# A change to a kernel

A Trainium2 kernel in raw Bass. Each change is traced through the code before it is run; then its result is given, and at the end why.

## The inputs

From the reference program:

~~~python
kernel_name = 'mk_adaln_d2_jaxref_r8_0af8b9'
~~~

The reference program's inputs, by name, type and shape:

~~~text
L0_attn_x: float32 [4, 1024, 128]
L0_attn_qkv_w: float32 [128, 384]
L0_attn_qkv_b: float32 [384]
L0_attn_out_w: float32 [128, 128]
L0_attn_out_b: float32 [128]
L0_attn_proj: float32 [16, 8, 64]
L0_ffn_Wr: float32 [128, 64]
L0_ffn_br: float32 [64]
L0_ffn_Wup: float32 [64, 128, 32]
L0_ffn_bup: float32 [64, 32]
L0_ffn_Wgate: float32 [64, 128, 32]
L0_ffn_bgate: float32 [64, 32]
L0_ffn_Wdown: float32 [64, 32, 128]
L0_ffn_bdown: float32 [64, 128]
L0_c: float32 [4, 128]
L0_wmod: float32 [128, 768]
L1_attn_W_qkv: float32 [384, 128]
L1_attn_W_out: float32 [128, 128]
L1_attn_b_out: float32 [128]
L1_ffn_w_gate: float32 [352, 128]
L1_ffn_w_up: float32 [352, 128]
L1_ffn_w_down: float32 [128, 352]
L1_c: float32 [4, 128]
L1_wmod: float32 [128, 768]
~~~

## The kernel

This version passes the check below. Parts that the changes do not touch are left out, as marked.

~~~python
from contextlib import ExitStack
import concourse.bass as bass
from concourse import mybir
F32 = mybir.dt.float32
F16 = mybir.dt.float16
BF16 = mybir.dt.bfloat16
U32 = mybir.dt.uint32
ALU = mybir.AluOpType
ACT = mybir.ActivationFunctionType
AX = mybir.AxisListType
ds = bass.ds
P = 128
NB = 4
L = 1024
T = NB * L
# ... lines 16 to 19 left out
E, HH = 64, 32
GS, NG = 64, T // 64
BUDGET = NG * 16
EBLK = E * HH // P
FS = 32768.0
LN_EPS = 1e-5
FIRST = 1
I_FF = 352
# ... lines 28 to 30 left out
    def __init__(self, eng, sem, turn=None, per=0, first=0):
        self.eng, self.sem, self.turn, self.per, self.n, self.first = eng, sem, turn, per, 0, first
# ... lines 33 to 50 left out
    step(nc.vector.tensor_reduce(mx, blocks(src), AX.X, ALU.max, apply_absolute_value=True))
# ... lines 52 to 54 left out
    return nc.vector.scalar_tensor_tensor(blocks(w["xn"][:, 0:n]), blocks(src), 1.0 - 2.0 ** -24,
                                          by_block(w["rc"][:, 0:n // 16]), ALU.mult, ALU.mult)
# ... lines 57 to 61 left out
    xn, m = w["xn"][:, 0:n], w["m"][:, 0:n]
# ... lines 63 to 67 left out
    xn = w["xn"][:, 0:n]
# ... lines 69 to 75 left out
def program(nc, x, qkv_w, qkv_b, out_w, out_b, proj, Wr, br, Wup, bup, Wgate, bgate, Wdown, bdown,
            c0, wmod0, W_qkv1, W_out1, b_out1, w_gate, w_up, w_down, c1, wmod1, out):
    hidden = nc.dram_tensor("hidden", (P, T // ST, EBLK // 2 * 3, ST), F32, kind="Internal").ap()
# ... lines 79 to 81 left out
    with ctx:
        def sb(name, shape, dt=F32):
            return ctx.enter_context(nc.sbuf_tensor(name, shape, dt))
        def scoped(stage):
# ... lines 86 to 98 left out
            def sem(name):
                taken.append(stage.enter_context(nc.semaphore(name)))
                return taken[-1]
            stage.callback(clear)
            return sem, stand
        banks = ctx.enter_context(nc.psum_tensor("bank", [P, 8, ST], F32))
        bank = [banks[:, i, :] for i in range(8)]
        XT = sb("XT", [P, T])
        Hhi, Hlo = sb("Hhi", [P, T], F16), sb("Hlo", [P, T], F16)
        ident = sb("ident", [P, P])
# ... lines 109 to 141 left out
        with ExitStack() as tmp:
            sem, stand = scoped(tmp)
            def tb(name, shape, dt=F32):
                return tmp.enter_context(nc.sbuf_tensor("prep_" + name, shape, dt))
# ... lines 146 to 150 left out
            sq = [tb(f"sq{i}", [P, ST]) for i in range(2)]
            rs, hf = ([tb(f"{n}{i}", [P, ST]) for i in range(4)] for n in ("rs", "hf"))
# ... lines 153 to 166 left out
            with nc.allow_non_contiguous_dma("small transposed weights"), nc.Block() as block:
                @block.sync
                def _(sp):
                    def load(which, dst, src):
                        sp.dma_start(dst, src).then_inc(s_[which], 16)
                        n_load[which] += 16
# ... lines 173 to 293 left out
                        nc.vector.tensor_tensor(xn[u][:], cen[u % 3], rs[u % 4][:], ALU.mult).then_inc(s_["xn"], 1)
# ... lines 295 to 335 left out
        SORTED_RUN = L // 2
# ... lines 337 to 346 left out
        def compare_exchange(dst, src, size, flip):
# ... lines 348 to 350 left out
            first, second = a[:, :, 0:m], a[:, :, m:size]
# ... lines 352 to 356 left out
        def sort_local(dve, a, stepped, base, pads, scores_in, first, last):
            held = HELD if a == 2 else None
            own = slice(a * SORTED_RUN, (a + 1) * SORTED_RUN)
# ... lines 360 to 367 left out
        class Router:
            def __init__(self, tag, tmp, sem):
                def tb(name, shape):
                    return tmp.enter_context(nc.sbuf_tensor(f"{tag}_{name}", shape, F32))
# ... lines 372 to 429 left out
                nc.vector.tensor_tensor(self.xn[:], self.xn[:], self.rs[:], ALU.mult).then_inc(self.s["xn"], 1)
# ... lines 431 to 433 left out
            def h_low(self, dve, s, u):
                own = slice(s * ST, (s + 1) * ST)
                dve.wait_ge(*self.done(u, "hi"))
                dve.wait_ge(*self.done(u, "h"))
                nc.vector.tensor_tensor(Hlo[:, own], self.hf[:], Hhi[:, own], ALU.subtract).then_inc(self.s["lo"], 1)
# ... lines 439 to 461 left out
        def causal_attention():
            NCH, NU = T // P, T // ST
            with ExitStack() as tmp:
                sem, stand = scoped(tmp)
                def tb(name, shape):
                    return tmp.enter_context(nc.sbuf_tensor("att_" + name, shape, F32))
# ... lines 468 to 478 left out
                pads = [sorting[:, i * SORTED_RUN:(i + 1) * SORTED_RUN] for i in range(2)]
# ... lines 480 to 493 left out
                rt = Router("att_rt", tmp, sem)
# ... lines 495 to 498 left out
                SORTS = {}
                for a, counts in enumerate(([6, 6, 6, 6, 6, 5, 5, 5], [8, 8, 8, 7, 7, 7], [7, 6, 6, 6])):
                    first = 0
# ... lines 502 to 505 left out
                MERGES = {26: (0, 5), 27: (5, 5)}
                stand(dma=list(s_load.values()))
                with nc.allow_non_contiguous_dma("small transposed weights"), nc.Block() as block:
                    @block.sync
                    def _(sp):
                        def load(which, dst, src):
                            sp.dma_start(dst, src).then_inc(s_load[which], 16)
                            n_load[which] += 16
# ... lines 514 to 545 left out
                    def _(pe):
# ... lines 547 to 656 left out
                        def chunk(t):
# ... lines 658 to 673 left out
                            if ph == 3:
                                if s + 1 < NU:
                                    pe.wait_ge(s_["vd"], FIRST + s + 2)
                                if s > 0:
                                    pe.wait_ge(*rt.logits_taken(s - 1))
# ... lines 679 to 804 left out
                    def _(dve):
                        def values(s):
# ... lines 807 to 811 left out
                            nc.vector.scalar_tensor_tensor(
                                v1[:, s % 2, :, :, 0:HD], psM.rearrange("p (c h e) -> p c h e", h=NH, e=HD), 1.0 / WS,
                                bv[:].rearrange("p (h e) -> p h e", e=HD).unsqueeze(1).to_broadcast([P, 4, NH, HD]),
                                ALU.mult, ALU.add).then_inc(s_["vd"], 1)
# ... lines 816 to 831 left out
                        def divide(t):
# ... lines 833 to 835 left out
                            nc.vector.tensor_scalar(den[:], res[:, :, HD], 1e-6, None, ALU.add).then_inc(s_["den"], 1)
# ... lines 837 to 842 left out
                        def add_x(s):
                            cols = slice(s * ST, (s + 1) * ST)
                            dve.wait_ge(s_["yd"], FIRST + s + 1)
                            nc.vector.tensor_tensor(XT[:, cols], XT[:, cols], yt[:], ALU.add).then_inc(s_["xu"], 1)
                        def sort(t, part):
                            if t in SORTS:
                                a, first, n = SORTS[t]
# ... lines 850 to 852 left out
                            if t in MERGES:
                                first, n = MERGES[t]
# ... lines 855 to 910 left out
                        def chunk(t):
# ... lines 912 to 932 left out
                            if ph == 2:
# ... lines 934 to 937 left out
                                if s > 0:
                                    rt.less_maximum(dve, psM, s - 1)
                            if ph == 3 and s > 0:
                                rt.take_scores(dve, psX[0], s - 1, s - 1)
                            weights(t)
                        values(0)
                        for t in range(NCH):
# ... lines 945 to 955 stand in the diff
            psC, psV = bank[7], bank[6]
            s_W, s_hh, s_dn = ([sem(f"ex_{n}{j}") for j in range(4)] for n in ("W", "hh", "dn"))
            s_pg = [[sem(f"ex_pg{i}{part}") for part in "ab"] for i in range(2)]
            s_pp = sem("ex_pp")
            s_D, s_dd, s_rec, s_y, s_x = (sem("ex_" + n) for n in ("D", "dd", "rec", "y", "x"))
            s_cen, s_sq, s_var, s_ln, s_rs, s_xn, s_h, s_hi, s_lo = (
                sem("ex_" + n) for n in ("cen", "sq", "var", "ln", "rs", "xn", "h", "hi", "lo"))
            def upto(eng, s, n):
                if not isinstance(n, int) or n > 0:
                    eng.wait_ge(s, FIRST + n)
            def tiles(eng, tile):
                tile(0, 0, 0, None)
                route_done(eng, 1)
                with eng.Fori(0, NB - 1) as r:
# ... lines 970 to 993 stand in the diff
                        for part in range(2):
                            pool.wait_ge(s_pg[j % 2][part], 16 + 16 * (t * 2 + j // 2 + 1))
                            u, g = (pg[j % 2][:, 3 * part + i, :] for i in (1, 2))
                            nc.gpsimd.tensor_tensor(u, u, g, ALU.mult).then_inc(s_pp, 1)
            def on_pe(pe):
# ... lines 999 to 1003 left out
                def variance(t):
                    upto(pe, s_sq, t + 1)
                    nc.tensor.matmul(psV[:, :], mean_w[:], sq[:], start=True, stop=True).then_inc(s_var, 1)
                def tile(t, j, b, before):
# ... lines 1008 to 1010 left out
                    for k in range(EBLK + AHEAD):
# ... lines 1012 to 1024 left out
                        if k >= AHEAD:
                            n = k - AHEAD
                            upto(pe, s_hh[n % 4], t * 4 + n // 4 + 1)
                            nc.tensor.matmul(psY[j][:, :], Wd[:, n, :], hh[n % 4][:], start=False,
                                             stop=n == EBLK - 1).then_inc(s_dn[n % 4], 1)
# ... lines 1030 to 1039 left out
            def on_act(act):
                def normal(t, b):
                    upto(act, s_cen, t + 1)
                    nc.scalar.activation(sq[:], psC[:, :], ACT.Square).then_inc(s_sq, 1)
                    upto(act, s_var, t + 1)
                    nc.scalar.activation(rs[:], psV[:, :], ACT.Ln, bias=eps_ln[:]).then_inc(s_ln, 1)
                    upto(act, s_ln, t + 1)
                    nc.scalar.activation(rs[:], rs[:], ACT.Exp, scale=-0.5).then_inc(s_rs, 1)
                    upto(act, s_xn, t + 1)
                    act.nop(nofuse=True)
                    nc.scalar.activation(Hhi[:, ds(t * ST, ST)], xn[:], ACT.Identity,
                                         bias=mod[:, 1, 0, ds(b, 1)],
                                         scale=mod[:, 1, 1, ds(b, 1)]).then_inc(s_hi, 1)
# ... lines 1053 to 1058 left out
            def on_dve(dve):
                def normalise(t, b):
                    upto(dve, s_rs, t + 1)
                    upto(dve, s_hi, t)
                    nc.vector.tensor_tensor(xn[:], psC[:, :], rs[:], ALU.mult).then_inc(s_xn, 1)
                    upto(dve, s_xn, t + 1)
                    upto(dve, s_lo, t)
                    nc.vector.tensor_scalar(hf[:], xn[:], mod[:, 1, 1, ds(b, 1)], mod[:, 1, 0, ds(b, 1)],
                                            ALU.mult, ALU.add).then_inc(s_h, 1)
                def h_low(t):
                    own = ds(t * ST, ST)
                    upto(dve, s_hi, t + 1)
                    upto(dve, s_h, t + 1)
                    nc.vector.tensor_tensor(Hlo[:, own], hf[:], Hhi[:, own], ALU.subtract).then_inc(s_lo, 1)
                def tile(t, j, b, before):
                    cols = ds(t * ST, ST)
                    for k in range(EBLK):
                        four, i = k // 4, k % 4
                        if i in (0, 2):
                            dve.wait_ge(s_pg[four % 2][i // 2], 16 + 16 * (t * 2 + four // 2 + 1))
# ... lines 1079 to 1088 left out
                        if k in (2, 4, 6, 8):
                            part = slice((k // 2 - 1) * P, k // 2 * P)
                            upto(dve, s_dd, t + 1)
                            nc.vector.reciprocal(rec[1][:, part], rec[0][:, part]).then_inc(s_rec, 1)
# ... lines 1093 to 1096 left out
                        if before is None:
                            beside(dve, k)
                    upto(dve, s_rec, t * 4 + 4)
                    upto(dve, s_dn[3], t * 4 + 4)
                    nc.vector.tensor_tensor(y[:], psY[j][:, :], rec[1][:], ALU.mult).then_inc(s_y, 1)
                    upto(dve, s_y, t + 1)
                    nc.vector.scalar_tensor_tensor(XT[:, cols], y[:], mod[:, 0, 5, ds(b, 1)],
                                                   XT[:, cols], ALU.mult, ALU.add).then_inc(s_x, 1)
# ... lines 1105 to 1111 stand in the diff
            ROUNDS = len(SHIFTS)
            AT_LOCAL, AT_HALF, AT_SWAP = 32, 45, 72
            BY_DVE = AT_SWAP + 10
            IN_ROUNDS, AHEAD = 14, 12
            NU_, NGT, NM, NOFF = 9, 6, 4, 4
            put_off = lambda m: m % 2 == 1
            puts = lambda m: m // 2
            kept = lambda m: m - m // 2
            copies = lambda m: puts(min(m, BY_DVE)) + max(m - BY_DVE, 0)
            slot = lambda m: m % EBLK // 2 * 3 + m % 2
            W = T // 2
            with ExitStack() as tmp:
                sem, stand = scoped(tmp)
                def tb(name, shape, dt=F32):
                    return tmp.enter_context(nc.sbuf_tensor("so_" + name, shape, dt))
                other = tb("other", [P, W])
                gmin = tb("gmin", [P, 32])
                kk, th = tb("kk", [P, 16]), tb("th", [P, 16])
                bits = tb("bits", [P, 8, 16], U32)
                cmp_, cnt = tb("cmp", [P, 16, 32], BF16), tb("cnt", [P, 16], F16)
                ok = tb("ok", [P, 16])
                key = [keys, tb("key1", [P, W])]
# ... lines 1134 to 1140 stand in the diff
                cg, cg16, need = tb("cg", [P, 1]), tb("cg16", [P, 1], F16), tb("need", [P, 1])
                ends, nd = tb("ends", [P, 16], F16), tb("nd", [P, 16])
                below = tb("below", [P, P], F16)
                same_half = tb("same_half", [P, P], F16)
                first_half = tb("first_half", [P, P], F16)
                same_e = tb("same_e", [P, P], F16)
                swap = tb("swap", [P, P], F16)
                ug = tb("ug", [P, NU_ + NGT, ST])
                u, g = [ug[:, i, :] for i in range(NU_)], [ug[:, NU_ + i, :] for i in range(NGT)]
                off = [tb(f"off{i}", [P, 2, ST]) for i in range(NOFF)]
                made = [tb(f"made{i}", [P, ST]) for i in range(NM)]
                psU, psG = bank[1:4], bank[4:7]
                s_U, s_G, s_u, s_g, s_made = (sem(f"so_{n}") for n in ("U", "G", "u", "g", "made"))
                s_store = [sem(f"so_store{i}") for i in range(NM)]
                s_off = [sem(f"so_off{i}") for i in range(NOFF)]
                fhi, flo = tb("fhi", [P, W], F16), tb("flo", [P, W], F16)
# ... lines 1157 to 1164 stand in the diff
                pads = [tb(f"pad{i}", [P, SORTED_RUN]) for i in range(2)]
                s_sort, s_held = sem("so_sort"), sem("so_held")
                def gate_taken(eng, m):
                    if m >= BY_DVE or m >= 0 and put_off(m):
                        eng.wait_ge(s_g, FIRST + copies(m + 1))
                    elif m >= 0:
                        eng.wait_ge(s_made, FIRST + kept(m + 1))
                PIECES = ((0, ST), (ST, W))
                s_P, s_F = sem("so_P"), sem("so_F")
                def choose(dve, i):
                    first, end = PIECES[i]
                    chunks = slice(first // P, end // P)
                    nc.vector.tensor_tensor(other[:, first:end].rearrange("p (c t) -> p c t", t=P),
                                            key[0][:, first:end].rearrange("p (c t) -> p c t", t=P),
                                            nd[:, chunks].unsqueeze(2).to_broadcast([P, (end - first) // P, P]),
                                            ALU.is_le).then_inc(s_le, 1)
                def scores(dve, i):
                    cols = slice(*PIECES[i])
                    dve.wait_ge(s_le, FIRST + i + 1)
                    nc.vector.tensor_tensor(other[:, cols], other[:, cols], from_v[:, cols], ALU.mult).then_inc(s_fd, 1)
                def low_parts(dve, i):
                    cols = slice(*PIECES[i])
                    dve.wait_ge(s_f, FIRST + i + 1)
                    nc.vector.scalar_tensor_tensor(flo[:, cols], other[:, cols], FS, fhi[:, cols], ALU.mult,
                                                   ALU.subtract).then_inc(s_fl, 1)
                def high_parts(act, i):
                    cols = slice(*PIECES[i])
                    act.wait_ge(s_fd, FIRST + i + 1)
                    nc.scalar.activation(fhi[:, cols], other[:, cols], ACT.Identity, scale=FS).then_inc(s_f, 1)
                def to_experts(pe, n):
                    i = 0 if n < 2 else 1
                    pe.wait_ge(s_f, FIRST + i + 1)
                    pe.wait_ge(s_fl, FIRST + i + 1)
# ... lines 1198 to 1208 left out
                def taken(act, n):
                    act.wait_ge(s_P, FIRST + n + 1)
                    nc.scalar.copy(F2[:, n * ST:(n + 1) * ST], bank[6 + n % 2]).then_inc(s_F, 1)
                def beside(eng, k):
                    if eng is nc.vector:
# ... lines 1214 to 1217 left out
                        if k == 7:
                            low_parts(eng, 1)
                    elif k >= EBLK - 4:
                        to_experts(eng, k - EBLK + 6)
                def route_done(eng, what):
                    if eng is nc.sync:
                        for i in range(NM):
# ... lines 1225 to 1234 stand in the diff
                            eng.wait_ge(s_g, FIRST + copies(ITEMS))
                            to_experts(eng, 0)
                            to_experts(eng, 1)
# ... lines 1238 to 1245 stand in the diff
                    @block.gpsimd
                    def _(pool):
                        step = Chain(pool, s_pc, first=FIRST)
                        for m in (below, same_half, first_half, same_e, swap, zero32):
                            step(nc.gpsimd.memset(m[:], 0.0))
                        step(nc.gpsimd.iota(kk[:], pattern=[[1, 16]], base=0, channel_multiplier=0,
# ... lines 1252 to 1254 left out
                        for h, o in ((a, z), (z, a)):
                            step(nc.gpsimd.memset(same_half[h, h], 1.0))
                            step(nc.gpsimd.memset(below[h, h], 1.0))
                            step(nc.gpsimd.affine_select(out=below[h, h], in_=below[h, h], compare_op=ALU.is_gt,
                                                         fill=0.0, base=0, pattern=[[1, E]], channel_multiplier=-1))
                            step(nc.gpsimd.memset(swap[h, o], 1.0))
                            step(nc.gpsimd.affine_select(out=swap[h, o], in_=swap[h, o], compare_op=ALU.is_equal,
                                                         fill=0.0, base=0, pattern=[[-1, E]], channel_multiplier=1))
                            step(nc.gpsimd.memset(same_e[h, :], 1.0))
                            step(nc.gpsimd.affine_select(out=same_e[h, :], in_=same_e[h, :], compare_op=ALU.is_equal,
# ... lines 1265 to 1271 stand in the diff
                            i = kept(m)
                            pool.wait_ge(s_g, FIRST + copies(m + 1))
                            pool.wait_ge(s_store[i % NM], 16 + 16 * (i // NM))
                            nc.gpsimd.tensor_tensor(made[i % NM][:], u[i % NU_][:], g[(i - kept(BY_DVE)) % NGT][:],
                                                    ALU.mult).then_inc(s_made, 1)
                        ex_pool(pool)
                    @block.scalar
                    def _(act):
# ... lines 1280 to 1283 left out
                        for m in range(ITEMS):
                            k, n = m % EBLK, m - BY_DVE
                            act.wait_ge(s_U, FIRST + m + 1)
                            if put_off(m):
                                i = puts(m)
                                act.wait_ge(s_off[i % NOFF], 16 + 16 * (i // NOFF))
                                to_u, to_g = off[i % NOFF][:, 0, :], off[i % NOFF][:, 1, :]
                            else:
                                i = kept(m)
                                if i >= NU_:
                                    act.wait_ge(s_made, FIRST + i - NU_ + 1)
                                to_u, to_g = u[i % NU_], g[(i - kept(BY_DVE)) % NGT]
                            nc.scalar.activation(to_u, psU[m % 3][:, :], ACT.Silu, bias=bu[:, k:k + 1],
                                                 scale=1.0 / WS).then_inc(s_u, 1)
                            if n >= 0 or put_off(m):
                                act.wait_ge(s_G, FIRST + m + 1)
                                act.wait_ge(s_u, FIRST + m + 1)
                                if not put_off(m) and kept(m) - kept(BY_DVE) >= NGT:
# ... lines 1302 to 1311 stand in the diff
                        high_parts(act, 1)
                        for n in range(2, T // ST):
                            taken(act, n)
                        ex_act(act)
                    @block.sync
                    def _(sp):
                        def store(first, last):
                            for m in range(first, last):
                                tile = hidden[:, m // EBLK, :, :]
                                if put_off(m):
                                    i = puts(m)
                                    sp.wait_ge(s_g, FIRST + copies(m + 1))
                                    sp.dma_start(tile[:, slot(m):slot(m) + 2, :], off[i % NOFF][:]).then_inc(
                                        s_off[i % NOFF], 16)
                                else:
# ... lines 1327 to 1336 stand in the diff
                    def _(pe):
                        rt.centre(pe, bank[0], LAST, 0)
                        rt.variance(pe, bank[7], 0)
                        def up_and_gate(first, last):
                            for m in range(first, last):
                                tile, k = m // EBLK, m % EBLK
                                cols, w = slice(tile * ST, tile * ST + ST), slice(k * P, k * P + P)
                                if m > 2:
                                    pe.wait_ge(s_u, FIRST + m - 2)
                                split_mm(nc, psU[m % 3][:, :], Wu[0][:, w], Wu[1][:, w], Hhi[:, cols],
                                         Hlo[:, cols]).then_inc(s_U, 1)
                                gate_taken(pe, m - 3)
                                split_mm(nc, psG[m % 3][:, :], Wg[0][:, w], Wg[1][:, w], Hhi[:, cols],
                                         Hlo[:, cols]).then_inc(s_G, 1)
# ... lines 1351 to 1353 left out
                        at = BY_DVE + AHEAD
                        up_and_gate(2, at)
                        pe.wait_ge(s_pc, FIRST + N_MASKS)
                        pe.wait_ge(*rt.done(0, "td"))
                        for r in range(ROUNDS):
                            pe.wait_ge(s_cnt, FIRST + r + 1)
# ... lines 1360 to 1363 left out
                            at += n
                        pe.wait_ge(s_eq, FIRST + 1)
                        nc.tensor.matmul(bank[0][:, 0:32], ones16[:], gt[:], start=True, stop=True)
                        nc.tensor.matmul(bank[0][:, 32:64], first_half[:], eq[:], start=True, stop=True)
                        nc.tensor.matmul(bank[0][:, 64:96], below[:], eq[:], start=True, stop=True)
                        nc.tensor.matmul(bank[0][:, 96:128], same_half[:], eq[:], start=True, stop=True).then_inc(s_pe, 1)
# ... lines 1370 to 1379 stand in the diff
                        ex_pe(pe)
                    @block.vector
                    def _(dve):
                        def rest(first, last):
                            sort_local(dve, 2, s_held, FIRST - HELD, pads, (), first, last)
                        n = HELD
# ... lines 1386 to 1394 left out
                        def products(n):
                            nonlocal made_n
                            for m in range(made_n, made_n + n):
# ... lines 1398 to 1402 left out
                                dve.wait_ge(s_store[i % NM], 16 + 16 * (i // NM))
                                nc.vector.scalar_tensor_tensor(made[i % NM][:], psG[m % 3][:, :], bg[:, k:k + 1],
                                                               u[i % NU_][:], ALU.add, ALU.mult).then_inc(s_made, 1)
# ... lines 1406 to 1415 left out
                        cur, at = key[0], 0
                        def exchange(size, flip, cols=slice(0, W)):
                            nonlocal cur, at
                            at = 1 - at
# ... lines 1420 to 1434 left out
                        nc.vector.tensor_tensor(key[0][0:E, :], key[1][0:E, :], other[0:E, ::-1], ALU.max)
                        step(nc.vector.tensor_tensor(key[0][E:P, :], key[1][E:P, :], other[E:P, ::-1], ALU.min))
                        cur, at = key[0], 0
                        m = W
                        while m > GS:
# ... lines 1440 to 1446 stand in the diff
                        for r in range(ROUNDS):
                            step(nc.vector.tensor_tensor(th[:].bitcast(U32), lo.bitcast(U32).to_broadcast([P, 16]),
                                                         bits[:, r, :], ALU.bitwise_or))
                            step(nc.vector.tensor_tensor(cmp_[:], G.unsqueeze(1).to_broadcast([P, 16, 32]),
                                                         th[:].unsqueeze(2).to_broadcast([P, 16, 32]), ALU.is_ge))
                            nc.vector.tensor_reduce(cnt[:], cmp_[:], AX.X, ALU.add).then_inc(s_cnt, 1)
# ... lines 1453 to 1460 left out
                        step(nc.vector.tensor_reduce(h01[:], bank[0][:, 0:64], AX.X, ALU.add))
                        step(nc.vector.tensor_tensor_scan(cum[:], bank[0][:, 96:128], zero32[:], 0.0, ALU.add, ALU.add))
                        step(nc.vector.tensor_tensor(cum[:], cum[:], bank[0][:, 96:128], ALU.subtract))
                        step(nc.vector.scalar_tensor_tensor(pre, bank[0][:, 64:96], h01[:], cum[:], ALU.add, ALU.add))
                        step(nc.vector.scalar_tensor_tensor(pre, pre, float(BUDGET), eq[:], ALU.is_lt, ALU.mult))
# ... lines 1466 to 1485 stand in the diff
                        dve.wait_ge(s_ofs, FIRST + 1)
                        nc.vector.tensor_scalar(nd[E:P, :], bank[0][E:P, 176:192], -1.0, need[E:P, :], ALU.mult, ALU.add)
                        nc.vector.tensor_scalar(nd[0:E, 1:16], bank[0][0:E, 176:191], -1.0, need[0:E, :], ALU.mult, ALU.add)
                        step(nc.vector.tensor_scalar(nd[0:E, 0:1], need[0:E, :], 1.0, None, ALU.mult))
                        step(nc.vector.tensor_scalar(nd[:], nd[:], 0.0, None, ALU.max))
                        choose(dve, 0)
# ... lines 1492 to 1495 left out
        def linear_attention(H32):
            EPS = 1e-6
            NT, CH = T // ST, ST // P
            with ExitStack() as tmp:
                sem, stand = scoped(tmp)
                def tb(name, shape):
                    return tmp.enter_context(nc.sbuf_tensor("la_" + name, shape, F32))
# ... lines 1503 to 1507 left out
                at, ot = ([tb(f"{n}{j}", [P, ST]) for j in range(2)] for n in ("at", "ot"))
                sq, rs, xn = (tb(n, [P, ST]) for n in ("sq", "rs", "xn"))
                names = ("one", "kv", "k", "v", "acc", "q", "qd", "kvd", "kT", "kTd", "M", "Md", "nd", "dn", "rd", "at",
                         "t", "ot", "x", "cen", "sq", "var", "ln", "rs", "xn", "h")
                s_ = {n: sem("la_" + n) for n in names}
                psKV, psQ, psA, psN, psS, psT, psC = bank[0:2], bank[2], bank[3], bank[4], bank[5], bank[6], bank[7]
                def upto(eng, name, n):
                    if n > 0:
                        eng.wait_ge(s_[name], FIRST + n)
# ... lines 1517 to 1520 left out
                with nc.Block() as block:
# ... lines 1522 to 1526 left out
                    def _(pe):
# ... lines 1528 to 1548 left out
                        def turned(b):
                            upto(pe, "kvd", b + 1)
                            upto(pe, "dn", 2 * b)
                            nc.tensor.transpose(psS[:, 0:P], kv[b % 2][:, 0:P], ident[:]).then_inc(s_["kT"], 1)
# ... lines 1553 to 1577 left out
                        def variance(t):
# ... lines 1579 to 1581 left out
                            nc.tensor.matmul(psQ, mean_w[:], sq[:], start=True, stop=True).then_inc(s_["var"], 1)
# ... lines 1583 to 1620 left out
                    def _(act):
# ... lines 1622 to 1635 left out
                        def square(t):
                            upto(act, "cen", t + 1)
                            upto(act, "var", t)
                            nc.scalar.activation(sq[:], psC, ACT.Square).then_inc(s_["sq"], 1)
                        def inverse_root(t):
                            upto(act, "var", t + 1)
                            upto(act, "xn", t)
                            nc.scalar.activation(rs[:], psQ, ACT.Ln, bias=eps_ln[:]).then_inc(s_["ln"], 1)
                            upto(act, "ln", t + 1)
                            nc.scalar.activation(rs[:], rs[:], ACT.Exp, scale=-0.5).then_inc(s_["rs"], 1)
# ... lines 1646 to 1678 left out
                    def _(dve):
                        def keys(g):
                            upto(dve, "v", g + 1)
                            upto(dve, "acc", g - 3)
                            nc.vector.tensor_scalar(kt[g % 4][:], psKV[g % 2].rearrange(
                                "p (i a e) -> p i a e", i=2, a=2)[:, :, 0, :], 0.0, WS * EPS, ALU.max,
                                ALU.add).then_inc(s_["k"], 1)
                        def queries(t):
                            upto(dve, "q", t + 1)
                            nc.vector.tensor_scalar(qT[:, t * ST:(t + 1) * ST], psQ, 0.0, WS * EPS, ALU.max,
                                                    ALU.add).then_inc(s_["qd"], 1)
# ... lines 1690 to 1698 left out
                        def divide(t):
# ... lines 1700 to 1706 left out
                            nc.vector.tensor_tensor(at[t % 2][:].rearrange("p (c e) -> p c e", e=P),
                                                    psN.rearrange("p (c e) -> p c e", e=P),
                                                    rd[:].unsqueeze(2).to_broadcast([P, CH, P]),
                                                    ALU.mult).then_inc(s_["at"], 1)
                        def add_x(t):
                            own = slice(t * ST, (t + 1) * ST)
                            upto(dve, "ot", t + 1)
                            nc.vector.tensor_tensor(XT[:, own], XT[:, own], ot[t % 2][:], ALU.add).then_inc(s_["x"], 1)
                        def normalise(t):
                            upto(dve, "rs", t + 1)
                            upto(dve, "h", t)
                            nc.vector.tensor_tensor(xn[:], psC, rs[:], ALU.mult).then_inc(s_["xn"], 1)
# ... lines 1719 to 1744 left out
        def fp4_network():
            CH = ST // P
            NT = T // ST
            with ExitStack() as tmp:
                sem, stand = scoped(tmp)
                def tb(name, shape, dt=F32):
                    return tmp.enter_context(nc.sbuf_tensor("ff_" + name, shape, dt))
# ... lines 1752 to 1777 left out
                with nc.Block() as block:
                    @block.tensor
                    def _(pe):
# ... lines 1781 to 1798 left out
                        def hidden_back(t, k, ps):
# ... lines 1800 to 1803 left out
                            for c in range(CH):
                                at = c * I_FF + k * P
# ... lines 1806 to 1969 left out
                            nc.gpsimd.tensor_tensor(w["xn"][:], w["xn"][:], w["m"][:], ALU.subtract).then_inc(s_grid, 1)
                            pool.wait_ge(s_grid, FIRST + t + 1)
                            upto(pool, s_T3, t * 3)
                            nc.gpsimd.tensor_tensor(blocks(hq[:]), blocks(w["xn"][:]), by_block(w["sc"][:]),
                                                    ALU.mult).then_inc(s_hq, 1)
# ... lines 1975 to 2007 left out
~~~

## The check

Each version is built for the chip and then run in the instruction-level simulator with its race detector on. The run must end, and the outputs must be finite and agree with the reference within bounds. A version can fail by a data race, a semaphore race, a deadlock, NaN or inf, wrong values, a read of memory that it has not written, or a refusal by the build. The simulator fills memory that was never written with NaN and refuses most reads of bytes that still belong to an earlier tile.

## Change 1, to the kernel above

~~~diff
--- before.py
+++ after.py
@@ -945,11 +945,11 @@
                             chunk(t)
                         divide(NCH - 1)
                         add_x(NU - 1)
-        def experts(sem, ug, spare, route_done, beside):
+        def experts(sem, ug, at, spare, route_done, beside):
             NT, AHEAD, NJ = T // ST, 2, EBLK // 4
-            pg = [ug[:, 6 * i:6 * i + 6, :] for i in range(2)]
+            pg = [ug[:, at[i]:at[i] + 6, :] for i in range(2)]
             parts = (slice(0, 3), slice(3, 6))
-            rec, y = [ug[:, 12, :], ug[:, 13, :]], ug[:, 14, :]
+            rec, y = [ug[:, at[2], :], ug[:, at[3], :]], ug[:, at[4], :]
             hh = spare[4:8]
             sq, rs, xn, hf = spare[0:4]
             psW, psY, psD = bank[0:4], bank[4:6], bank[6]
@@ -970,24 +970,24 @@
                     tile(r * 2 + 1, 1, r, r)
                     tile(r * 2 + 2, 0, r + 1, r)
                 tile(NT - 1, 1, NB - 1, NB - 1)
+            def load(sp, t, j, part):
+                own = parts[part]
+                sp.dma_start(pg[j % 2][:, own, :], hidden[:, ds(t, 1), 6 * j + own.start:6 * j + own.stop, :].rearrange(
+                    "p t k c -> p (t k) c")).then_inc(s_pg[j % 2][part], 16)
             def on_sp(sp):
-                def load(t, j, part):
-                    own = parts[part]
-                    sp.dma_start(pg[j % 2][:, own, :], hidden[:, ds(t, 1), 6 * j + own.start:6 * j + own.stop, :].rearrange(
-                        "p t k c -> p (t k) c")).then_inc(s_pg[j % 2][part], 16)
                 def buffer_used(t, j, part):
                     for i in (2 * part, 2 * part + 1):
                         sp.wait_ge(s_hh[i], FIRST + t * 4 + j + 1)
-                route_done(sp, load)
+                route_done(sp, 0)
                 with sp.Fori(0, NT - 1) as t:
                     for j in range(NJ):
                         for part in range(2):
                             buffer_used(t, j, part)
-                            load(t + (j + 2) // NJ, (j + 2) % NJ, part)
+                            load(sp, t + (j + 2) // NJ, (j + 2) % NJ, part)
                 for j in range(NJ - 2):
                     for part in range(2):
                         buffer_used(NT - 1, j, part)
-                        load(NT - 1, j + 2, part)
+                        load(sp, NT - 1, j + 2, part)
             def on_pool(pool):
                 for t in range(NT):
                     for j in range(NJ):
@@ -1105,7 +1105,7 @@
                 tiles(dve, tile)
                 normalise(NT - 1, NB - 1)
                 h_low(NT - 1)
-            return on_sp, on_pe, on_act, on_dve, on_pool, s_pg[0] + s_pg[1]
+            return on_sp, on_pe, on_act, on_dve, on_pool, load, s_pg[0] + s_pg[1]
         def route():
             ITEMS = T // ST * EBLK
             SHIFTS = (27, 23, 19, 15, 11, 7, 3, 0)
@@ -1134,7 +1134,8 @@
                 gt, eq, sel = tb("gt", [P, 32], F16), tb("eq", [P, 32], F16), tb("sel", [P, 32], F16)
                 h01, ne, lo_s, cum = tb("h01", [P, 1]), tb("ne", [P, 1]), tb("lo", [P, 1]), tb("cum", [P, 32])
                 zero32 = tb("zero32", [P, 32])
-                vv, v = tb("vv", [P, 2]), tb("v", [P, 1])
+                vh, v_1, vr, v = tb("vh", [P, 1]), tb("v_1", [1, E]), tb("vr", [1, P]), tb("v", [P, 1])
+                v_row, v_col = bank[7][0:1, 192:192 + P], bank[7][:, 192 + P:193 + P]
                 from_v = tb("from_v", [P, W])
                 scr = bank[7]
                 G, lo, pre, gm, chosen = (scr[:, 32 * i:32 * i + n] for i, n in enumerate((32, 1, 32, 32, 32)))
@@ -1157,8 +1158,8 @@
                 s_pc, s_dve, s_top = sem("so_pc"), sem("so_dve"), sem("so_top")
                 s_sw, s_cnt, s_tot = sem("so_sw"), sem("so_cnt"), sem("so_tot")
                 s_eq, s_pe, s_sel, s_ne = (sem("so_" + n) for n in ("eq", "pe", "sel", "ne"))
-                s_fl, s_fd, s_vh, s_vo, s_cg, s_cgt, s_ends, s_ofs, s_f, s_le = (
-                    sem("so_" + n) for n in ("fl", "fd", "vh", "vo", "cg", "cgt", "ends", "ofs", "f", "le"))
+                s_fl, s_fd, s_vh, s_vo, s_cg, s_cgt, s_ends, s_ofs, s_f, s_le, s_sorted, s_vr = (
+                    sem("so_" + n) for n in ("fl", "fd", "vh", "vo", "cg", "cgt", "ends", "ofs", "f", "le", "sorted", "vr"))
                 N_MASKS = 22
                 last, LAST = NB - 1, T // ST - 1
                 rt = Router("so_rt", tmp, sem)
@@ -1225,10 +1226,6 @@
                             eng.wait_ge(s_store[i], 16 + 16 * (kept(ITEMS) // NM))
                         for i in range(NOFF):
                             eng.wait_ge(s_off[i], 16 + 16 * (puts(ITEMS) // NOFF))
-                        what(0, 0, 0)
-                        what(0, 0, 1)
-                        what(0, 1, 0)
-                        what(0, 1, 1)
                     elif eng is nc.tensor:
                         if what == 0:
                             eng.wait_ge(s_u, FIRST + ITEMS)
@@ -1238,8 +1235,19 @@
                         eng.wait_ge(s_F, FIRST + (1 if what == 0 else T // ST))
                     elif eng is nc.vector and what == 0:
                         eng.wait_ge(s_made, FIRST + kept(ITEMS))
-                ex_sp, ex_pe, ex_act, ex_dve, ex_pool, s_pg = experts(
-                    sem, ug, [t[:] for t in (rt.sq, rt.rs, rt.xn, pads[0], *made)],
+                        for i in range(NM):
+                            eng.wait_ge(s_store[i], 16 + 16 * (kept(ITEMS) // NM))
+                AT = (1, 7, 13, 14, 0)
+                def first_loads(sp, i):
+                    for j in range(2):
+                        for part in range(2):
+                            slots = range(AT[j] + 3 * part, AT[j] + 3 * part + 3)
+                            if i == max(max(n for n in range(kept(ITEMS)) if n % NU_ == k) if k < NU_ else
+                                        max(n for n in range(kept(BY_DVE), kept(ITEMS))
+                                            if (n - kept(BY_DVE)) % NGT == k - NU_) for k in slots):
+                                ex_load(sp, 0, j, part)
+                ex_sp, ex_pe, ex_act, ex_dve, ex_pool, ex_load, s_pg = experts(
+                    sem, ug, AT, [t[:] for t in (rt.sq, rt.rs, rt.xn, pads[0], *made)],
                     route_done, beside)
                 stand(dma=s_store + s_off + s_pg)
                 with nc.allow_low_precision("counts up to 2048, exact in float16"), nc.Block() as block:
@@ -1265,7 +1273,7 @@
                                                          fill=0.0, base=0, pattern=[[0, 2], [-1, E]],
                                                          channel_multiplier=1))
                         assert step.n == N_MASKS
-                        pool.wait_ge(s_cnt, FIRST + 1)
+                        pool.wait_ge(s_sorted, FIRST + 1)
                         for m in range(BY_DVE, ITEMS):
                             if put_off(m):
                                 continue
@@ -1302,10 +1310,6 @@
                                     act.wait_ge(s_made, FIRST + kept(m) - NGT + 1)
                                 nc.scalar.activation(to_g, psG[m % 3][:, :], ACT.Identity,
                                                      bias=bg[:, k:k + 1]).then_inc(s_g, 1)
-                            if n == AHEAD + IN_ROUNDS - 1:
-                                act.wait_ge(s_vh, FIRST + 1)
-                                act.dma_start(vv[0:E, 1:2], vv[E:P, 0:1]).then_inc(s_vo, 16)
-                                act.dma_start(vv[E:P, 1:2], vv[0:E, 0:1]).then_inc(s_vo, 16)
                         high_parts(act, 0)
                         for n in range(2):
                             taken(act, n)
@@ -1327,10 +1331,16 @@
                                     i = kept(m)
                                     sp.wait_ge(s_made, FIRST + i + 1)
                                     sp.dma_start(tile[:, slot(m), :], made[i % NM][:]).then_inc(s_store[i % NM], 16)
+                                    if first > 0:
+                                        first_loads(sp, i)
                         store(0, AT_SWAP)
                         sp.wait_ge(s_top, FIRST + 1)
                         sp.dma_start(other[0:E, :], key[1][E:P, :]).then_inc(s_sw, 16)
                         sp.dma_start(other[E:P, :], key[1][0:E, :]).then_inc(s_sw, 16)
+                        for i in range(NM):
+                            sp.wait_ge(s_store[i], 16 + 16 * ((kept(EBLK) - i + NM - 1) // NM))
+                        for i in range(NOFF):
+                            sp.wait_ge(s_off[i], 16 + 16 * ((puts(EBLK) - i + NOFF - 1) // NOFF))
                         store(AT_SWAP, ITEMS)
                         ex_sp(sp)
                     @block.tensor
@@ -1370,10 +1380,15 @@
                         up_and_gate(at, at + 1)
                         pe.wait_ge(s_sel, FIRST + 1)
                         nc.tensor.matmul(bank[0][:, 128:160], same_e[:], sel[:], start=True, stop=True).then_inc(s_ne, 1)
-                        up_and_gate(at + 1, at + 7)
+                        pe.wait_ge(s_vh, FIRST + 1)
+                        nc.tensor.transpose(v_row, vh[:], ident[:]).then_inc(s_vo, 1)
+                        up_and_gate(at + 1, at + 2)
+                        pe.wait_ge(s_vr, FIRST + 2)
+                        nc.tensor.transpose(v_col, vr[0:1, :], ident[0:1, 0:1]).then_inc(s_vo, 1)
+                        up_and_gate(at + 2, at + 5)
                         pe.wait_ge(s_cg, FIRST + 1)
                         nc.tensor.matmul(bank[0][:, 160:161], same_e[:], cg16[:], start=True, stop=True).then_inc(s_cgt, 1)
-                        up_and_gate(at + 7, at + 9)
+                        up_and_gate(at + 5, at + 9)
                         pe.wait_ge(s_ends, FIRST + 1)
                         nc.tensor.matmul(bank[0][:, 176:192], swap[:], ends[:], start=True, stop=True).then_inc(s_ofs, 1)
                         up_and_gate(at + 9, ITEMS)
@@ -1440,7 +1455,8 @@
                             exchange(m, False)
                             m //= 2
                         groups = cur[:].rearrange("p (g k) -> p g k", k=GS)
-                        step(nc.vector.memset(lo, 0.0))
+                        nc.vector.memset(lo, 0.0).then_inc(s_sorted, 1)
+                        dve.wait_ge(s_sorted, FIRST + 1)
                         step(nc.vector.tensor_reduce(G, groups, AX.X, ALU.add))
                         step(nc.vector.tensor_reduce(gmin[:], groups, AX.X, ALU.min))
                         dve.wait_ge(s_pc, FIRST + N_MASKS)
@@ -1466,20 +1482,26 @@
                         nc.vector.tensor_tensor(sel[:], pre, gt[:], ALU.add).then_inc(s_sel, 1)
                         step(nc.vector.tensor_tensor(chosen, pre, gt[:], ALU.add))
                         step(nc.vector.scalar_tensor_tensor(gm, chosen, 0.0, gmin[:], ALU.is_equal, ALU.max))
-                        nc.vector.tensor_reduce(vv[:, 0:1], gm, AX.X, ALU.min).then_inc(s_vh, 1)
+                        nc.vector.tensor_reduce(vh[:], gm, AX.X, ALU.min).then_inc(s_vh, 1)
                         dve.wait_ge(s_ne, FIRST + 1)
                         step(nc.vector.tensor_reduce(ne[:], bank[0][:, 128:160], AX.X, ALU.add))
-                        dve.wait_ge(s_vh, FIRST + 1)
-                        dve.wait_ge(s_vo, FIRST + 32)
-                        step(nc.vector.tensor_reduce(v[:], vv[:], AX.X, ALU.min))
+                        dve.wait_ge(s_vo, FIRST + 1)
+                        nc.vector.tensor_copy(v_1[0:1, :], v_row[:, 0:E]).then_inc(s_vr, 1)
+                        dve.wait_ge(s_vr, FIRST + 1)
+                        nc.vector.tensor_tensor(vr[0:1, :].rearrange("p (h e) -> p h e", e=E),
+                                                v_1[0:1, :].unsqueeze(1).to_broadcast([1, 2, E]),
+                                                v_row[:, E:P].unsqueeze(1).to_broadcast([1, 2, E]),
+                                                ALU.min).then_inc(s_vr, 1)
+                        dve.wait_ge(s_vo, FIRST + 2)
+                        step(nc.vector.tensor_copy(v[:], v_col))
                         step(nc.vector.tensor_scalar(key[0][:], RS[:], v[:], None, ALU.is_gt, ALU.add, accum_out=cg[:]))
                         nc.vector.tensor_reduce(cg16[:], cg[:], AX.X, ALU.max).then_inc(s_cg, 1)
                         step(nc.vector.tensor_scalar(key[1][:], RS[:], v[:], None, ALU.is_equal))
+                        step(nc.vector.tensor_tensor_scan(other[:], key[1][:], key[1][:], 0.0, ALU.add, ALU.max))
+                        run = other[:].rearrange("p (c t) -> p c t", t=P)
                         dve.wait_ge(s_cgt, FIRST + 1)
                         step(nc.vector.scalar_tensor_tensor(need[:], ne[:], float(GS), bank[0][:, 160:161], ALU.mult,
                                                             ALU.subtract))
-                        step(nc.vector.tensor_tensor_scan(other[:], key[1][:], key[1][:], 0.0, ALU.add, ALU.max))
-                        run = other[:].rearrange("p (c t) -> p c t", t=P)
                         nc.vector.tensor_reduce(ends[:], run[:, :, P - 1:P], AX.X, ALU.max).then_inc(s_ends, 1)
                         step(nc.vector.tensor_tensor(key[0][:], other[:], key[1][:], ALU.mult))
                         nc.vector.scalar_tensor_tensor(from_v[:], RS[:], v[:], RS[:], ALU.is_ge, ALU.mult)
~~~

### Trace

1. Hunks in order.
- `experts` takes `at`; `pg`, `rec` and `y` are placed in `ug` by `at`.
- `load` moves out of `on_sp` and takes `sp`; `route_done(sp, 0)`.
- `load` is returned.
- `vv` is replaced by `vh`, `v_1 [1,64]`, `vr [1,128]`; `v_row` and `v_col` are bank 7 columns 192:320 and 320.
- New semaphores `s_sorted`, `s_vr`.
- `route_done` for sync drops the four loads.
- The vector branch gains `s_store` waits; `AT` and `first_loads` are new.
- Pool waits on `s_sorted`, not `s_cnt`.
- Act loses the two `vv` DMAs.
- SP calls `first_loads` and waits for tile 0's stores.
- PE gains two transposes, and its item ranges are re-cut.
- DVE: `memset(lo)` increments `s_sorted`; the `v` path is new; the scan moves up.

2. Slots. `AT = (1,7,13,14,0)` gives pg[0] = 1..6, pg[1] = 7..12, rec = 13 and 14, y = 0. That covers 15 slots, exactly `NU_ + NGT` = 9 + 6, with no overlap.

3. Does `first_loads` overwrite a slot still in use, or skip a load? With ST = 512, ITEMS = 8 * 16 = 128, kept(128) = 64 and kept(82) = 41. The last u users are i = 55, 56, 57, 58, 59, 60, 61, 62 for slots 1..8, and 63 for slot 0. The g slot is 9 + (i-41)%6: slot 9 last at 59, 10 at 60, 11 at 61, 12 at 62, 13 at 63, 14 at 58. The loads fire at 57 (slots 1-3), 60 (4-6), 62 (7-9) and 62 (10-12), once each. All four numbers are i of even m above 72, so `store(AT_SWAP, ITEMS)` meets them. Before each, SP has passed `sp.wait_ge(s_made, FIRST + i + 1)`, so the product that last read the slot is complete, and no later Act write targets it.

4. Are the hidden bytes of tile 0 landed by then? SP waits `s_store[i]` for 16 + 16*((8-i+3)//4) = 48 for i = 0..3, and `s_off[i]` for 48 likewise. Each has two tile-0 stores. Could a partial third store fill the count? Product i+4 waits `s_store` for the previous store's full count before `made` is rewritten, and Act does the same on `s_off`, so one DMA is in flight per semaphore. The Trainium skill's warning (DMA bandwidth and descriptors page) about two DMAs sharing a count does not bite. The waits concern stores already issued, so they cannot block for ever. The j = 2, 3 loads and later tiles stay behind `route_done(sp, 0)`, which still waits for everything.

5. What rode on the old late loads? A DVE wait on `s_pg` used to imply all stores done, and `hh = spare[4:8]` is `made`, which those stores read. The added loop waits 16 + 16*(64//4) = 272 on each `s_store`. The vector branch also waits `s_made` for 64, which covers y in slot 0 and rec in slot 13 (last read at i = 63). The call `route_done(dve, 0)` is in left-out lines; its place is not shown. `rec[0]`'s writer is also left out; it follows `psD`. Pool's in-place pg products come after its own last item and wait `s_pg` at 32, the first load's full count.

6. Can those DVE waits close a cycle? The last stores need PE, Act and Pool items up to 127. PE's printed waits in that stretch are on `s_sel`, `s_vh`, `s_vr`, `s_cg`, `s_ends`, all incremented before `choose`. No cycle appears.

7. `s_made` is incremented by DVE (41 times), then Pool. Does the earlier start mix them? `memset(lo)` comes after the exchange loop, and between it and the first `s_cnt` increment no `products` call stands in the printed lines. So the same DVE products precede `s_sorted` as preceded `s_cnt`. VectorE's queue is strict FIFO by the skill's tensor engine page; the memset finishes behind them. Both sides use FIRST + 1. `dve.wait_ge(s_sorted, FIRST + 1)` keeps the wait that `step` gave before G is written in bank 7. The chain loses one count; no printed line reads `s_dve` from another engine.

8. PSUM bank 7. Transpose one waits `s_vh`, that is, after the last `gm` read. DVE then only reads bank 0 (128:160) and waits `s_vo` FIRST + 1. The PE's previous bank 0 write carries `s_ne`, so bank 0 is quiet during that read: the next bank 0 write waits `s_cg`. `v_row` is read twice, and the second read increments `s_vr` to FIRST + 2; PE waits for that before writing `v_col`. DVE meanwhile waits `s_vo` FIRST + 2. Act uses banks 1-6 here. Columns 192:321 miss scr's 0:160. No bank conflict.

9. Operands. `vh [128,1]` with `ident [128,128]` gives [1,128]; `vr [1,128]` with `ident[0:1,0:1]` gives [128,1]. All are fp32, under 512 columns, starting at partition 0. The DVE min reads one PSUM and one SBUF input, legal by the skill's PSUM page. `v_1` is written before its read, with the `s_vr` wait FIRST + 1 between. `vh` is written on all 128 partitions. `vr` is filled in both halves.

10. Values. vr[h*64+e] = min(vh[e], vh[64+e]); its transpose puts this on each partition, the same as the old min over own and swapped halves. An fp32 transpose moves the values.

11. Removed waits. `dve.wait_ge(s_vh)` guarded DVE's own read of `vv`; DVE no longer reads `vh`. Act's `s_vh` wait only served its DMAs. `s_vo` is no longer a DMA semaphore and its base was FIRST before too, since it was never in `stand(dma=...)`.

12. The moved scan reads key[1] after its step, and writes `other`. `need` still reads bank 0 column 160 after `s_cgt`, and completes through `step` before `s_ends` lets PE write 176:192. No conflict.

13. PE ranges: (at, at+1), (at+1, at+2), (at+2, at+5), (at+5, at+9), (at+9, 128) are contiguous. While PE sits in `wait_ge(s_vh)`, DVE needs only `s_sel` work; for `s_vr`, only `s_ne` and the first transpose; for `s_cg`, the second. Each is already issued. Space grows by under 1 KiB; the total cannot be formed.

14. Weighing: the riskiest new access is the early load into `ug`, closed by the `s_made` wait together with the 48 counts on tile 0's stores. The reuse of `made` as `hh` is closed by the new DVE `s_store` loop, though its call site is unseen. The forecast is that the version passes.

Verdict before the run: it passes the check (chance of passing: 83 in 100).

### Result

The version passed the check. It also gave the right result on a Trainium2 chip.

## Why change 1 passed

A near version failed with a data race:

~~~text
PsumBankConflict: PSUM bank conflict (core 0): PE WRITE(bank) and the earlier DVE READ(bank) both use PSUM bank 0, partitions 0-31, and nothing orders them: the earlier instruction is DVE instruction #911 and engine PE is only synchronized with DVE instructions through #910.
[cut]
~~~

From that version to this one:

~~~diff
--- before.py
+++ after.py
@@ -1500,8 +1500,8 @@
                         step(nc.vector.tensor_tensor_scan(other[:], key[1][:], key[1][:], 0.0, ALU.add, ALU.max))
                         run = other[:].rearrange("p (c t) -> p c t", t=P)
-                        nc.vector.tensor_reduce(ends[:], run[:, :, P - 1:P], AX.X, ALU.max).then_inc(s_ends, 1)
                         dve.wait_ge(s_cgt, FIRST + 1)
                         step(nc.vector.scalar_tensor_tensor(need[:], ne[:], float(GS), bank[0][:, 160:161], ALU.mult,
                                                             ALU.subtract))
+                        nc.vector.tensor_reduce(ends[:], run[:, :, P - 1:P], AX.X, ALU.max).then_inc(s_ends, 1)
                         step(nc.vector.tensor_tensor(key[0][:], other[:], key[1][:], ALU.mult))
                         nc.vector.scalar_tensor_tensor(from_v[:], RS[:], v[:], RS[:], ALU.is_ge, ALU.mult)
~~~

The easiest place to break is PSUM bank 0. PE writes `bank[0][:, 176:192]` after `pe.wait_ge(s_ends, FIRST + 1)`, while DVE reads `bank[0][:, 160:161]` to form `need`. The columns are disjoint. The PSUM page still reports a TensorE write overlapping a VectorE read in one bank and quadrant as a collision, and the message applies the bank rule.

This version closes it by order. The `need` instruction runs inside `step(...)`, and only after it comes the reduce into `ends` with `.then_inc(s_ends, 1)`. PE's wait therefore covers the bank 0 read.

In the near version the `ends` reduce stood before `dve.wait_ge(s_cgt, FIRST + 1)` and `need`, so `s_ends` said nothing about that read. The message has PE synchronized with DVE only through #910 and the unordered bank 0 read at #911. Likely #910 is the `ends` reduce, #911 is `need`, and the PE write is the `swap` matmul. Moving the scan up is harmless, because it touches only `other` and `key[1]`.

The new transposes keep to the same rule in bank 7. `v_row` is written after `s_vh`, `v_col` after `s_vr` reaches FIRST + 2, and DVE reads each after its own `s_vo` count.

The trace in hindsight. The forecast was right. Step 12 decided it: `need` completes before `s_ends` lets PE write 176:192. Step 14 names the early loads as the riskiest access and does not list this one.

Step 6 is false in "PE's printed waits in that stretch are on `s_sel`, `s_vh`, `s_vr`, `s_cg`, `s_ends`, all incremented before `choose`". `up_and_gate` also waits on `s_u`, and `gate_taken` on `s_g`, which Act advances in that stretch.

Step 5 rested on the left-out call of `route_done` on DVE. Step 7 took the DVE products to be unchanged, though the body of `step` is left out. The pass settles for the checked run that neither hid a race or a deadlock.

To carry over. When DVE work is reordered around a semaphore that releases a PE write, check that every earlier DVE read of that PSUM bank, even at other columns, completes before the increment.
